# A change to a kernel

A Trainium2 kernel in raw Bass. Each change is traced through the code before it is run; then its result is given, and at the end why.

## The inputs

From the reference program:

~~~python
kernel_name = 'mk_xattn_seq_d2_seqx_r2_f9e0b3'
~~~

The reference program's inputs, by name, type and shape:

~~~text
x: float32 [64, 256, 512]
ctx_512: float32 [64, 256, 256]
L0_xattn_Wq: float32 [512, 512]
L0_xattn_bq: float32 [512]
L0_xattn_Wk: float32 [256, 512]
L0_xattn_bk: float32 [512]
L0_xattn_Wv: float32 [256, 512]
L0_xattn_bv: float32 [512]
L0_xattn_Wo: float32 [512, 512]
L0_xattn_bo: float32 [512]
L1_xattn_Wq: float32 [512, 512]
L1_xattn_bq: float32 [512]
L1_xattn_Wk: float32 [256, 512]
L1_xattn_bk: float32 [512]
L1_xattn_Wv: float32 [256, 512]
L1_xattn_bv: float32 [512]
L1_xattn_gamma: float32 [512]
L1_xattn_beta: float32 [512]
~~~

## The kernel

This version passes the check below. Parts that the changes do not touch are left out, as marked.

~~~python
import concourse.bass as bass
from concourse import mybir
from contextlib import ExitStack
P = 128
NSEQ, S, D, L = 64, 256, 512, 256
H = 512
PAIRS = NSEQ // 2
DT, LT, HT, ST = D // P, L // P, H // P, S // P
# ... lines 9 to 26 stand in the diff
        return (self.last if last else self.body).index(name)
    def number(self, name, i, last=False):
        if i is None:
            return self.index(name, i, last)
# ... lines 31 to 38 stand in the diff
    x_v = x.rearrange("(n s) (p q) d -> n p s (q d)", s=2, q=ST)
    c_v = ctxt.rearrange("(n s) (p q) d -> n p s (q d)", s=2, q=ST)
    o_v = out.rearrange("(n s) (p q) d -> n p s (q d)", s=2, q=ST)
    with ExitStack() as stack:
        def sb(name, shape, dt=f32):
            return stack.enter_context(nc.sbuf_tensor(name, shape, dt))
        def split(name, shape):
            return [sb(name + "_hi", shape, f32r), sb(name + "_lo", shape, f32r)]
        def sem(name):
            return stack.enter_context(nc.semaphore(name))
# ... lines 49 to 64 stand in the diff
        half = sb("half", [P, 2 * ST])
        X = sb("X", [P, 2 * ST, D])
        R = [sb(f"R{n}", [P, 2 * ST, D]) for n in range(2)]
# ... lines 68 to 77 stand in the diff
        yT = split("yT", [P, 2, DT, S])
        E1 = sb("E1", [P, 2 * ST, S])
        w = split("w", [P, 2, ST, S])
        wcT = split("wcT", [P, 2, LT, S])
        srow = sb("srow", [P, 2, S], f32r)
        nmax0, Z0, rz0 = sb("nmax0", [P, 4]), sb("Z0", [P, 4]), sb("rz0", [P, 4])
        nmax1, Z1, rz1 = sb("nmax1", [P, 4]), sb("Z1", [P, 4]), sb("rz1", [P, 4])
        stats = sb("stats", [P, 4, 6])
        msum = sb("msum", [P, 4, 2])
# ... lines 87 to 93 stand in the diff
        su_full = sem("su_full")
        su_act, su_dve = sem("su_act"), sem("su_dve")
# ... lines 96 to 104 stand in the diff
        R_set = sem("R_set")
        mv_set = sem("mv_set")
        norm_set = sem("norm_set")
        Y_set = sem("Y_set")
        Y_mul = sem("Y_mul")
        Y_done = sem("Y_done")
        Cs_hi = sem("Cs_hi")
        norm_step = sem("norm_step")
        rz0_set = sem("rz0_set")
        ln_step = sem("ln_step")
        XS = X[:, :, :].rearrange("p a b -> p (a b)")
        WqN = R[0][:, :, :]
        WqT = R[1][:, :, :]
        WkN = E0[:, :, :].rearrange("p a b -> p (a b)").rearrange("p (t n) -> p t n", t=LT)
        WkT = E1[:, :, :]
# ... lines 120 to 125 stand in the diff
            return ap.bitcast(f32)
        @block.sync
        def _(sp):
            def rows(a):
# ... lines 130 to 134 left out
            sp.wait_ge(su_full, 6)
            sp.dma_start(WqN, rows(Wq1)).then_inc(w_in[4], 16)
            sp.dma_start(WkN, rows(Wk1)).then_inc(w_in[5], 16)
            sp.wait_ge(su_full, 8)
            sp.dma_start(WvN, rows(Wv1)).then_inc(w_in[6], 16)
            sp.wait_ge(su_dve, 13)
            sp.dma_start(C[:, :, :].rearrange("p (s q) l -> p s (q l)", s=2), c_v[0]).then_inc(c_in, 16)
            sp.wait_ge(su_full, 13)
            sp.dma_start(X[:, :, :].rearrange("p (s q) d -> p s (q d)", s=2), x_v[0]).then_inc(x_in, 16)
            def load(n):
                first = isinstance(n, int) and n == 1
# ... lines 146 to 162 left out
        def _(pe):
            def product(dst, stat, mov, k, first=True):
                for t in range(k):
                    for n, (a, b) in enumerate(((0, 0), (0, 1), (1, 0))):
                        last = nc.tensor.matmul(dst, stat(a, t), mov(b, t), start=(first and t == 0 and n == 0),
                                                stop=(t == k - 1 and n == 2))
                return last
# ... lines 170 to 206 left out
            last.then_inc(su_full, 1)
# ... lines 208 to 210 left out
            last.then_inc(su_full, 1)
            pe.wait_ge(su_dve, 10)
            pe.wait_ge(w_in[4], 16)
            for h in range(HT):
                transposes(bank[h], [WqN[:, d, h::HT] for d in range(DT)]).then_inc(su_full, 1)
            pe.wait_ge(w_in[5], 16)
            for h in range(0, HT, 2):
                transposes(bank[4 + h // 2], [WkN[:, l, k::HT] for k in (h, h + 1)
# ... lines 219 to 233 stand in the diff
                k = ring.number(name, i, last)
                if not (isinstance(k, int) and k < 2):
                    pe.wait_ge(free, k - 1)
            def tp(name, i, last, src):
                take(TP, name, i, last, tp_free)
                transposes(tp_bank[TP.bank(name, i, last)], src).then_inc(tp_full, 1)
            def tp_ready(name, i, last):
                pe.wait_ge(tp_free, TP.number(name, i, last) + 1)
            def pj_ready(name, i, last):
                pe.wait_ge(pj_free, PJ.number(name, i, last) + 1)
            def cT_(l, i):
                tp(f"cT{l}", i, False, [C[:, r, l * P:(l + 1) * P] for r in range(4)])
            def xT_(d, i):
                tp(f"xT{d}", i, False, [X[:, r, d * P:(d + 1) * P] for r in range(4)])
            def u_(l, i):
# ... lines 249 to 278 stand in the diff
                for l in range(LT):
                    done = product(pj_bank[PJ.bank(name, i, last)][:, l * S:(l + 1) * S],
                                   lambda a, t: Cs[par][a][:, 2 * s + t, l * P:(l + 1) * P],
                                   lambda b, t: PT[b][:, s, t, :], ST)
                done.then_inc(pj_full, 1)
            def out_(r, i, last):
                s, q = divmod(r, ST)
                if q == 0:
                    pj_ready("P" + "ab"[s], i, last)
# ... lines 288 to 309 stand in the diff
                take(PJ, name, i, last, pj_free)
                for l in range(LT):
                    done = product(pj_bank[PJ.bank(name, i, last)][:, l * S:(l + 1) * S],
                                   lambda a, t: Cs[par][a][:, 2 * s + t, l * P:(l + 1) * P],
                                   lambda b, t: w[b][:, s, t, :], ST)
# ... lines 315 to 320 stand in the diff
                    for b in range(2):
                        done = nc.tensor.matmul(dst, pick[:, :], w[b][:, s, t, :], start=(t == 0 and b == 0),
                                                stop=(t == ST - 1 and b == 1))
                done.then_inc(tp_full, 1)
            def pred_(r, i, last):
                s, q = divmod(r, ST)
                if q == 0:
                    pj_ready("w" + "ab"[s], i, last)
                    tp_ready("s" + "ab"[s], i, last)
                take(OT, f"pred{r}", i, last, ot_free)
                dst = ot_bank[OT.bank(f"pred{r}", i)][:, :]
# ... lines 332 to 340 stand in the diff
            pe.wait_ge(x_in, 16)
            for d in range(DT):
                xT_(d, None)
# ... lines 344 to 397 stand in the diff
                body(2 * j, 0, False)
                body(2 * j + 1, 1, False)
            body(PAIRS - 2, 0, False)
            body(PAIRS - 1, 1, True)
        @block.scalar
        def _(act):
            def copy(dst, src, **kw):
                return nc.scalar.activation(dst, src, ACT.Copy, **kw)
            for n, v in enumerate((bq0, bv0, bk1)):
                act.dma_start(bcol[:, n, :], v.rearrange("(p t) -> p t", p=P)).then_inc(b_in, 16)
# ... lines 408 to 410 left out
            for h in range(HT):
                act.wait_ge(su_full, h + 1)
                copy(WqT[:, h, :], bank[h][:, :]).then_inc(su_act, 1)
            act.wait_ge(su_full, 10)
            for n in range(2):
                copy(A0[0][:, 2 * n:2 * n + 2, :], bank[n][:, :].rearrange("p (a b) -> p a b", a=2),
                     scale=SCALE).then_inc(su_act, 1)
            act.wait_ge(su_full, 12)
            copy(Bv[0][:, 0, :], bank[4][:, :])
            copy(Bv[0][:, 1, :], bank[5][:, :]).then_inc(su_act, 1)
            for h in range(HT):
                act.wait_ge(su_full, 14 + h)
# ... lines 423 to 431 stand in the diff
                copy(dst, tp_bank[TP.bank(name, i, last)][:, cols]).then_inc(tp_hi, 1)
            def pj(name, i, last, dst, bias=None):
                k = PJ.number(name, i, last)
                act.wait_ge(pj_full, k + 1)
                src = pj_bank[PJ.bank(name, i, last)][:, :]
                if bias is None:
# ... lines 438 to 453 stand in the diff
                    r = 2 * s + m
                    done = copy(w[0][:, s, m, :], E1[:, r, :], scale=rz1[:, r:r + 1])
                done.then_inc(w_hi, 1)
            def s_(s, i, last):
                tp("s" + "ab"[s], i, last, srow[:, s, :], slice(0, S))
            def normalise(r, i, par):
                if r == 0:
                    act.wait_ge(norm_set, i + 1)
                    if not (isinstance(i, int) and i == 0):
                        act.wait_ge(y_out, 16 * i)
                nc.scalar.activation(Y[:, r, :], R[par][:, r, :], ACT.Identity, bias=nmr[:, r:r + 1],
                                     scale=rstd[:, r:r + 1]).then_inc(Y_set, 1)
            def context(i, par):
                act.wait_ge(c_in, 16 * i + 16)
# ... lines 468 to 481 stand in the diff
                tp(f"yT{'ab'[s]}{n}", i, last, yT[0][:, s, 2 * n:2 * n + 2, :].rearrange("p a b -> p (a b)"))
            act.wait_ge(b_in, 7 * 16)
            for r in (0, 32):
                copy(bvK[r:r + 1, :], bv1_b[r:r + 1, :])
            copy(w[0][64:65, :, :, :].rearrange("p a b c -> p (a b c)")[:, 0:D], bv1_b[64:65, :]
                 ).then_inc(su_act, 1)
# ... lines 488 to 515 stand in the diff
                yT_(0, 1, i, last)
                if not last:
# ... lines 518 to 544 stand in the diff
                body(2 * j, 0, False)
                body(2 * j + 1, 1, False)
            body(PAIRS - 2, 0, False)
# ... lines 548 to 551 left out
        def _(dve):
# ... lines 553 to 559 left out
            nc.vector.memset(ones_f[:, :], 1.0).then_inc(su_dve, 1)
# ... lines 561 to 565 left out
            dve.wait_ge(su_dve, 1)
# ... lines 567 to 569 left out
            for h in range(0, HT, 2):
                dve.wait_ge(su_full, 7 + h // 2)
                nc.vector.tensor_copy(WvT[:, h:h + 2, :], bank[6 + h // 2][:, :].rearrange(
                    "p (a b) -> p a b", a=2)).then_inc(su_dve, 1)
            for n in range(2):
                dve.wait_ge(su_act, 5 + n)
                nc.vector.scalar_tensor_tensor(
                    A0[1][:, 2 * n:2 * n + 2, :].rearrange("p a b -> p (a b)"), bank[n][:, :], SCALE,
                    fp(A0[0][:, 2 * n:2 * n + 2, :].rearrange("p a b -> p (a b)")),
                    ALU.mult, ALU.subtract).then_inc(su_dve, 1)
            dve.wait_ge(su_full, 11)
            nc.vector.tensor_scalar(c0[:, :], bank[2][:, 0:LT], SCALE, None, ALU.mult).then_inc(su_dve, 1)
            dve.wait_ge(su_act, 7)
# ... lines 583 to 602 stand in the diff
                                    ALU.subtract).then_inc(su_dve, 1)
            dve.wait_ge(su_dve, 17)
            def tp(name, i, last, dst, hi):
                dve.wait_ge(tp_hi, TP.number(name, i, last) + 1)
                minus(dst, tp_bank[TP.bank(name, i, last)][:, :], hi).then_inc(tp_free, 1)
            def pj(name, i, last, dst, hi, bias=None):
                dve.wait_ge(pj_hi, PJ.number(name, i, last) + 1)
                src = pj_bank[PJ.bank(name, i, last)][:, :]
                if bias is None:
                    minus(dst, src, hi).then_inc(pj_free, 1)
# ... lines 613 to 633 stand in the diff
                name = "s" + "ab"[s]
                dve.wait_ge(tp_hi, TP.number(name, i, last) + 1)
                minus(srow[32:33, s, :], tp_bank[TP.bank(name, i, last)][32:33, 0:S], srow[32:33, s, :]
                      ).then_inc(tp_free, 1)
            def yT_(s, n, i, last):
# ... lines 639 to 646 stand in the diff
                    dve.wait_ge(R_set, i + 1)
                    dve.wait_ge(rz0_set, i + 1)
                dve.wait_ge(ot_full, OT.number(f"out{r}", i, last) + 1)
# ... lines 650 to 657 stand in the diff
                for m in range(ST):
                    r = 2 * s + m
                    done = nc.vector.scalar_tensor_tensor(w[1][:, s, m, :], E1[:, r, :], rz1[:, r:r + 1],
                                                          fp(w[0][:, s, m, :]), ALU.mult, ALU.subtract)
                done.then_inc(w_lo, 1)
            def x2(r, i, last, par):
                dve.wait_ge(ot_full, OT.number(f"pred{r}", i, last) + 1)
                nc.vector.tensor_tensor(R[par][:, r, :], ot_bank[OT.bank(f"pred{r}", i)][:, :],
                                        R[par][:, r, :], ALU.add).then_inc(ot_free, 1)
            def statistics(r, i, par):
                if r == 0:
                    dve.wait_ge(ot_free, 8 * i + 8)
                nc.vector.bn_stats(stats[:, r, :], R[par][:, r, :]).then_inc(ln_step, 1)
            def variances(i):
# ... lines 672 to 679 left out
                dve.wait_ge(ln_step, 6 * i + 6)
                if not (isinstance(i, int) and i == 0):
                    dve.wait_ge(norm_set, i)
# ... lines 683 to 750 stand in the diff
                body(2 * j, 0, False)
                body(2 * j + 1, 1, False)
            body(PAIRS - 2, 0, False)
# ... lines 754 to 758 left out
        def _(pool):
# ... lines 760 to 763 left out
            def context(i, par):
                pool.wait_ge(Cs_hi, i + 1)
                nc.gpsimd.tensor_tensor(Cs[par][1][:, :, :], C[:, :, :], fp(Cs[par][0][:, :, :]),
                                        ALU.subtract).then_inc(Cs_set, 1)
            def residual(i, par, first=False):
# ... lines 769 to 771 left out
                for r in range(4):
                    done = nc.gpsimd.tensor_tensor(R[par][:, r, :], X[:, r, :], c1_b[:, :], ALU.add)
# ... lines 774 to 779 left out
            def finish(i):
                for r in range(5):
# ... lines 782 to 785 left out
                    if r > 0:
                        pool.wait_ge(Y_mul, 4 * i + r)
                        done = nc.gpsimd.tensor_tensor(Y[:, r - 1, :], Y[:, r - 1, :], beta_b[:, :], ALU.add)
                done.then_inc(Y_done, 1)
            def body(i, par, first=False):
# ... lines 791 to 826 left out
~~~

## The check

Each version is built for the chip and then run in the instruction-level simulator with its race detector on. The run must end, and the outputs must be finite and agree with the reference within bounds. A version can fail by a data race, a semaphore race, a deadlock, NaN or inf, wrong values, a read of memory that it has not written, or a refusal by the build. The simulator fills memory that was never written with NaN and refuses most reads of bytes that still belong to an earlier tile.

## Change 1, to the kernel above

~~~diff
--- before.py
+++ after.py
@@ -9,18 +9,16 @@
 W = 2 * S
 SCALE = float(H) ** -0.5
 EPS = 1e-6
-TP_BODY = ["PTa", "PTb", "cT0", "cT1", "xT0", "xT1", "xT2", "xT3", "yTa0", "yTa1", "yTb0", "yTb1",
-           "sa", "sb"]
-PJ_BODY = ["G2", "G3", "Pa", "Pb", "u0", "u1", "wa", "G0", "wb", "G1"]
-SC_BODY = ["S1a", "S1b", "S0a", "S0b"]
+TP_BODY = ["cT0", "cT1", "xT0", "xT1", "xT2", "xT3", "yTa0", "yTa1", "yTb0", "ga", "yTb1", "gb",
+           "sa", "PTa", "sb", "PTb"]
+PJ_BODY = ["Pa", "Pb", "u0", "va", "u1", "vb", "wa", "wb"]
 OT_BODY = ["out0", "out1", "out2", "out3", "pred0", "pred1", "pred2", "pred3"]
-TP_FRONT = ["cT0", "cT1", "xT0", "xT1", "xT2", "xT3"]
-PJ_FRONT = ["u0", "u1", "G0", "G1"]
-SC_FRONT = ["S0a", "S0b"]
+TP_FRONT = ["cT0", "cT1", "xT0", "xT1", "xT2", "xT3", "PTa", "PTb"]
+PJ_FRONT = ["u0", "u1"]
 class Ring:
     def __init__(self, front, body):
         self.front, self.body = front, body
-        self.last = [n for n in body if n not in front or n in ("G2", "G3")]
+        self.last = [n for n in body if n not in front]
     def index(self, name, i, last):
         if i is None:
             return self.front.index(name)
@@ -31,8 +29,9 @@
         return i * len(self.body) + (len(self.front) + self.index(name, i, last))
     def bank(self, name, i, last=False):
         return self.index(name, i, last) % 2
-TP, PJ, SC, OT = (Ring(TP_FRONT, TP_BODY), Ring(PJ_FRONT, PJ_BODY), Ring(SC_FRONT, SC_BODY),
-                  Ring([], OT_BODY))
+TP, PJ, OT = Ring(TP_FRONT, TP_BODY), Ring(PJ_FRONT, PJ_BODY), Ring([], OT_BODY)
+def following(i):
+    return 0 if i is None else i + 1
 def build(nc, x, ctxt, Wq0, bq0, Wk0, Wv0, bv0, Wo0, bo0, Wq1, Wk1, bk1, Wv1, bv1, gamma, beta, out):
     f32, f32r = mybir.dt.float32, mybir.dt.float32r
     ALU, ACT, AX = mybir.AluOpType, mybir.ActivationFunctionType, mybir.AxisListType
@@ -49,16 +48,15 @@
         ident = sb("ident", [P, P])
         A0 = split("A0", [P, DT, L])
         Bv = split("Bv", [P, LT, D])
-        A1T = split("A1T", [P, LT, D])
+        A1 = split("A1", [P, DT, L])
         V1 = split("V1", [P, LT, D])
         pick = sb("pick", [P, P], f32r)
         pick_f = sb("pick_f", [P, P])
         ones_f = sb("ones_f", [P, P])
         bvK = sb("bvK", [P, D], f32r)
         c0 = sb("c0", [P, LT])
-        g1 = sb("g1", [P, DT])
+        g1_b = sb("g1_b", [P, D])
         c1_b = sb("c1_b", [P, D])
-        bv1_b = sb("bv1_b", [P, D])
         gamma_b = sb("gamma_b", [P, D])
         beta_b = sb("beta_b", [P, D])
         bcol = sb("bcol", [P, 3, HT])
@@ -68,10 +66,13 @@
         Y = sb("Y", [P, 2 * ST, D])
         C = sb("C", [P, 2 * ST, L])
         Cs = [split(f"C{n}", [P, 2 * ST, L]) for n in range(2)]
-        cT = split("cT", [P, LT, W])
+        cTs = [split(f"cT{n}", [P, LT, W]) for n in range(2)]
         xT = split("xT", [P, DT, W])
         uT = split("uT", [P, LT, W])
-        G = split("G", [P, DT, W])
+        vT = split("vT", [P, 2, LT, S])
+        gx = sb("gx", [P, D])
+        gcol = sb("gcol", [P, 4])
+        gT = sb("gT", [P, 2, S])
         E0 = sb("E0", [P, 2 * ST, S])
         PT = split("PT", [P, 2, ST, S])
         PcT = split("PcT", [P, 2, LT, S])
@@ -87,7 +88,8 @@
         mdif, msq, vin = (sb(n, [P, 4]) for n in ("mdif", "msq", "vin"))
         ve, rstd, nmu, nmr = (sb(n, [P, 4]) for n in ("ve", "rstd", "nmu", "nmr"))
         bank = [stack.enter_context(nc.psum_tensor(f"bank{n}", [P, 512], f32)) for n in range(8)]
-        tp_bank, pj_bank, sc_bank, ot_bank = bank[0:2], bank[2:4], bank[4:6], bank[6:8]
+        tp_bank, pj_bank, ot_bank = bank[0:2], bank[2:4], bank[6:8]
+        S0_bank, S1_bank = bank[4], bank[5]
         w_in = [sem(f"w_in{n}") for n in range(7)]
         b_in = sem("b_in")
         const_set = sem("const_set")
@@ -96,9 +98,11 @@
         x_in, c_in, y_out = sem("x_in"), sem("c_in"), sem("y_out")
         tp_full, tp_hi, tp_free = sem("tp_full"), sem("tp_hi"), sem("tp_free")
         pj_full, pj_hi, pj_free = sem("pj_full"), sem("pj_hi"), sem("pj_free")
-        sc_full, sc_free = sem("sc_full"), sem("sc_free")
         ot_full, ot_free = sem("ot_full"), sem("ot_free")
-        neg_max = sem("neg_max")
+        S0_full, neg_max0, E0_set = sem("S0_full"), sem("neg_max0"), sem("E0_set")
+        S1_full, neg_max1, E1_set = sem("S1_full"), sem("neg_max1"), sem("E1_set")
+        S1_sum = sem("S1_sum")
+        g_set = sem("g_set")
         rz1_set = sem("rz1_set")
         w_hi, w_lo = sem("w_hi"), sem("w_lo")
         Cs_set = sem("Cs_set")
@@ -120,6 +124,8 @@
         WvN = C[:, :, :].rearrange("p a b -> p (a b)").rearrange("p (t n) -> p t n", t=LT)
         WvT = XS[:, 0:HT * L].rearrange("p (t n) -> p t n", t=HT)
         WoN = Y[:, :, :]
+        bv1_b = gx
+        bkw = Y[:, 0, :].rearrange("p (t n) -> p t n", t=HT)
         bvw = XS[:, HT * L:HT * L + HT * P].rearrange("p (t n) -> p t n", t=HT)
         block = stack.enter_context(nc.Block())
         def fp(ap):
@@ -219,15 +225,16 @@
                                               for l in range(LT)]).then_inc(su_full, 1)
             pe.wait_ge(su_act, 11)
             pe.wait_ge(su_dve, 12)
-            for l in range(LT):
-                for h in range(HT):
-                    last = nc.tensor.matmul(bank[6 + l][:, :], WkT[:, h, l * P:(l + 1) * P], WqT[:, h, :],
-                                            start=(h == 0), stop=(h == HT - 1))
-            last.then_inc(su_full, 1)
-            for d in range(DT):
-                for h in range(HT):
-                    last = nc.tensor.matmul(bank[5][:, d:d + 1], WqT[:, h, d * P:(d + 1) * P],
-                                            bcol[:, 2, h:h + 1], start=(h == 0), stop=(h == HT - 1))
+            for d in range(0, DT, 2):
+                for k in (d, d + 1):
+                    for h in range(HT):
+                        last = nc.tensor.matmul(bank[6 + d // 2][:, (k - d) * L:(k - d + 1) * L],
+                                                WqT[:, h, k * P:(k + 1) * P], WkT[:, h, :],
+                                                start=(h == 0), stop=(h == HT - 1))
+                last.then_inc(su_full, 1)
+            for h in range(HT):
+                last = nc.tensor.matmul(bank[5][:, :], bkw[:, h, :], WqT[:, h, :],
+                                        start=(h == 0), stop=(h == HT - 1))
             last.then_inc(su_full, 1)
             pe.wait_ge(su_dve, 17)
             def take(ring, name, i, last, free):
@@ -249,30 +256,22 @@
                 take(PJ, f"u{l}", i, False, pj_free)
                 product(pj_bank[PJ.bank(f"u{l}", i)][:, :], lambda a, t: A0[a][:, t, l * P:(l + 1) * P],
                         lambda b, t: xT[b][:, t, :], DT).then_inc(pj_full, 1)
-            def G_(d, i, last):
-                take(PJ, f"G{d}", i, last, pj_free)
-                product(pj_bank[PJ.bank(f"G{d}", i, last)][:, :],
-                        lambda a, t: A1T[a][:, t, d * P:(d + 1) * P],
-                        lambda b, t: cT[b][:, t, :], LT).then_inc(pj_full, 1)
-            def S0_(s, i):
-                name = "S0" + "ab"[s]
-                take(SC, name, i, False, sc_free)
+            def S0_(s, i, par):
+                if i is not None or s > 0:
+                    pe.wait_ge(E0_set, 2 * following(i) + s)
                 for q in range(ST):
                     r = s * S + q * P
-                    last = product(sc_bank[SC.bank(name, i)][:, q * S:(q + 1) * S],
+                    last = product(S0_bank[:, q * S:(q + 1) * S],
                                    lambda a, t: uT[a][:, t, r:r + P],
-                                   lambda b, t: cT[b][:, t, s * S:(s + 1) * S], LT)
-                last.then_inc(sc_full, 1)
-            def PT_(s, i, last):
-                name = "PT" + "ab"[s]
-                if isinstance(i, int) and i == 0:
-                    pe.wait_ge(sc_free, SC.number("S0" + "ab"[s], None) + 1)
-                else:
-                    pe.wait_ge(sc_free, SC.number("S0" + "ab"[s], i - 1) + 1)
-                tp(name, i, last, [E0[:, 2 * s + q, k * P:(k + 1) * P] for k in range(ST) for q in range(ST)])
+                                   lambda b, t: cTs[par][b][:, t, s * S:(s + 1) * S], LT)
+                last.then_inc(S0_full, 1)
+            def PT_(s, i):
+                pe.wait_ge(E0_set, 2 * following(i) + (s + 1))
+                tp("PT" + "ab"[s], i, False,
+                   [E0[:, 2 * s + q, k * P:(k + 1) * P] for k in range(ST) for q in range(ST)])
             def Pc_(s, i, last, par):
                 name = "P" + "ab"[s]
-                tp_ready("PT" + "ab"[s], i, last)
+                tp_ready("PT" + "ab"[s], None if isinstance(i, int) and i == 0 else i - 1, False)
                 if s == 0:
                     pe.wait_ge(Cs_set, i + 1)
                 take(PJ, name, i, last, pj_free)
@@ -288,22 +287,32 @@
                 take(OT, f"out{r}", i, last, ot_free)
                 product(ot_bank[OT.bank(f"out{r}", i)][:, :], lambda a, t: PcT[a][:, s, t, q * P:(q + 1) * P],
                         lambda b, t: Bv[b][:, t, :], LT).then_inc(ot_full, 1)
-            def yT_(s, n, i, last):
+            def yT_(s, n, i, last, par):
                 pe.wait_ge(ot_free, OT.number(f"out{2 * s + 1}", i, last) + 1)
-                tp(f"yT{'ab'[s]}{n}", i, last, [R_(i, last)[:, 2 * s + q, d * P:(d + 1) * P]
+                tp(f"yT{'ab'[s]}{n}", i, last, [R[par][:, 2 * s + q, d * P:(d + 1) * P]
                                                 for d in (2 * n, 2 * n + 1) for q in range(ST)])
-            def S1_(s, i, last):
-                name = "S1" + "ab"[s]
+            def g_(s, i, last):
+                pe.wait_ge(g_set, 4 * i + (2 * s + 2))
+                tp("g" + "ab"[s], i, last, [gcol[:, r:r + 1].to_broadcast([P, P]) for r in (2 * s, 2 * s + 1)])
+            def v_(s, i, last):
+                name = "v" + "ab"[s]
                 tp_ready(f"yT{'ab'[s]}1", i, last)
-                take(SC, name, i, last, sc_free)
-                if s == 0:
-                    pj_ready("G3", i, last)
+                take(PJ, name, i, last, pj_free)
+                for l in range(LT):
+                    done = product(pj_bank[PJ.bank(name, i, last)][:, l * S:(l + 1) * S],
+                                   lambda a, t: A1[a][:, t, l * P:(l + 1) * P],
+                                   lambda b, t: yT[b][:, s, t, :], DT)
+                done.then_inc(pj_full, 1)
+            def S1_(s, i, last, par):
+                pj_ready("v" + "ab"[s], i, last)
+                if not (isinstance(i, int) and i == 0 and s == 0):
+                    pe.wait_ge(S1_sum, 2 * i + s)
                 for m in range(ST):
                     c = s * S + m * P
-                    done = product(sc_bank[SC.bank(name, i, last)][:, m * S:(m + 1) * S],
-                                   lambda a, t: G[a][:, t, c:c + P],
-                                   lambda b, t: yT[b][:, s, t, :], DT)
-                done.then_inc(sc_full, 1)
+                    done = product(S1_bank[:, m * S:(m + 1) * S],
+                                   lambda a, t: cTs[par][a][:, t, c:c + P],
+                                   lambda b, t: vT[b][:, s, t, :], LT)
+                done.then_inc(S1_full, 1)
             def wc_(s, i, last, par):
                 name = "w" + "ab"[s]
                 pe.wait_ge(w_lo, 2 * i + (s + 1))
@@ -315,6 +324,7 @@
                 done.then_inc(pj_full, 1)
             def s_(s, i, last):
                 name = "s" + "ab"[s]
+                pe.wait_ge(w_lo, 2 * i + (s + 1))
                 take(TP, name, i, last, tp_free)
                 dst = tp_bank[TP.bank(name, i, last)][:, 0:S]
                 for t in range(ST):
@@ -332,9 +342,6 @@
                 nc.tensor.matmul(dst, srow[:, s, q * P:(q + 1) * P], bvK[:, :], start=True, stop=False)
                 product(dst, lambda a, t: wcT[a][:, s, t, q * P:(q + 1) * P],
                         lambda b, t: V1[b][:, t, :], LT, first=False).then_inc(ot_full, 1)
-            R_now = [None]
-            def R_(i, last):
-                return R_now[0]
             pe.wait_ge(c_in, 16)
             cT_(0, None)
             cT_(1, None)
@@ -344,54 +351,55 @@
             tp_ready("xT3", None, False)
             u_(0, None)
             u_(1, None)
-            G_(0, None, False)
-            G_(1, None, False)
             pj_ready("u1", None, False)
-            S0_(0, None)
-            S0_(1, None)
+            S0_(0, None, 0)
+            S0_(1, None, 0)
+            PT_(0, None)
+            PT_(1, None)
             def body(i, par, last):
-                R_now[0] = R[par]
-                PT_(0, i, last)
-                G_(2, i, last)
-                PT_(1, i, last)
-                G_(3, i, last)
+                Pc_(0, i, last, par)
                 if not last:
                     pe.wait_ge(c_in, 16 * i + 32)
                     cT_(0, i)
-                Pc_(0, i, last, par)
+                Pc_(1, i, last, par)
                 if not last:
                     cT_(1, i)
-                Pc_(1, i, last, par)
-                if not last:
                     pe.wait_ge(x_in, 16 * i + 32)
                 for r in range(4):
+                    out_(r, i, last)
                     if not last:
                         xT_(r, i)
-                    out_(r, i, last)
-                yT_(0, 0, i, last)
-                yT_(0, 1, i, last)
+                yT_(0, 0, i, last, par)
+                yT_(0, 1, i, last, par)
                 if not last:
                     tp_ready("xT3", i, last)
                     u_(0, i)
-                yT_(1, 0, i, last)
-                S1_(0, i, last)
-                yT_(1, 1, i, last)
+                yT_(1, 0, i, last, par)
+                v_(0, i, last)
+                g_(0, i, last)
+                yT_(1, 1, i, last, par)
                 if not last:
                     u_(1, i)
-                S1_(1, i, last)
+                S1_(0, i, last, par)
+                v_(1, i, last)
+                g_(1, i, last)
+                if not last:
+                    pj_ready("u1", i, last)
+                    S0_(0, i, 1 - par)
+                s_(0, i, last)
+                S1_(1, i, last, par)
                 wc_(0, i, last, par)
                 if not last:
-                    pj_ready("u1", i, last)
-                    S0_(0, i)
-                    S0_(1, i)
-                    G_(0, i, last)
-                s_(0, i, last)
+                    S0_(1, i, 1 - par)
+                    PT_(0, i)
+                pred_(0, i, last)
                 wc_(1, i, last, par)
                 s_(1, i, last)
-                if not last:
-                    G_(1, i, last)
-                for r in range(4):
-                    pred_(r, i, last)
+                pred_(1, i, last)
+                if not last:
+                    PT_(1, i)
+                pred_(2, i, last)
+                pred_(3, i, last)
             body(0, 0, False)
             body(1, 1, False)
             with pe.Fori(1, PAIRS // 2 - 1) as j:
@@ -423,9 +431,10 @@
                 copy(WqT[:, h, :], bank[h][:, :]).then_inc(su_act, 1)
             act.wait_ge(w_in[6], 16)
             copy(V1[0][:, :, :], WvN).then_inc(su_act, 1)
-            act.wait_ge(su_full, 20)
-            for l in range(LT):
-                copy(A1T[0][:, l, :], bank[6 + l][:, :], scale=SCALE).then_inc(su_act, 1)
+            for n in range(2):
+                act.wait_ge(su_full, 20 + n)
+                copy(A1[0][:, 2 * n:2 * n + 2, :], bank[6 + n][:, :].rearrange("p (a b) -> p a b", a=2),
+                     scale=SCALE).then_inc(su_act, 1)
             def tp(name, i, last, dst, cols=slice(0, 512)):
                 k = TP.number(name, i, last)
                 act.wait_ge(tp_full, k + 1)
@@ -438,16 +447,20 @@
                     copy(dst, src).then_inc(pj_hi, 1)
                 else:
                     nc.scalar.activation(dst, src, ACT.Identity, bias=bias).then_inc(pj_hi, 1)
-            def exps(layer, s, i, last):
-                name = f"S{layer}" + "ab"[s]
-                E, Z, nmax = (E0, Z0, nmax0) if layer == 0 else (E1, Z1, nmax1)
-                act.wait_ge(neg_max, SC.number(name, i, last) + 1)
+            def exps0(s, i):
+                act.wait_ge(neg_max0, 2 * following(i) + (s + 1))
                 for q in range(ST):
                     r = 2 * s + q
-                    done = nc.scalar.activation(E[:, r, :],
-                                                sc_bank[SC.bank(name, i, last)][:, q * S:(q + 1) * S],
-                                                ACT.Exp, bias=nmax[:, r:r + 1], accum_out=Z[:, r:r + 1])
-                done.then_inc(sc_free, 1)
+                    done = nc.scalar.activation(E0[:, r, :], S0_bank[:, q * S:(q + 1) * S],
+                                                ACT.Exp, bias=nmax0[:, r:r + 1], accum_out=Z0[:, r:r + 1])
+                done.then_inc(E0_set, 1)
+            def exps1(s, i):
+                act.wait_ge(neg_max1, 2 * i + (s + 1))
+                for m in range(ST):
+                    r = 2 * s + m
+                    done = nc.scalar.activation(E1[:, r, :], E1[:, r, :],
+                                                ACT.Exp, bias=nmax1[:, r:r + 1], accum_out=Z1[:, r:r + 1])
+                done.then_inc(E1_set, 1)
             def w_(s, i):
                 act.wait_ge(rz1_set, 2 * i + (s + 1))
                 for m in range(ST):
@@ -468,14 +481,16 @@
                 if not (isinstance(i, int) and i < 2):
                     act.wait_ge(pj_full, PJ.number("wb", i - 2) + 1)
                 copy(Cs[par][0][:, :, :], C[:, :, :]).then_inc(Cs_hi, 1)
-            def cT_(l, i):
-                tp(f"cT{l}", i, False, cT[0][:, l, :])
+            def cT_(l, i, par):
+                tp(f"cT{l}", i, False, cTs[par][0][:, l, :])
             def xT_(d, i):
                 tp(f"xT{d}", i, False, xT[0][:, d, :])
             def u_(l, i):
                 pj(f"u{l}", i, False, uT[0][:, l, :], c0[:, l:l + 1])
-            def G_(d, i, last):
-                pj(f"G{d}", i, last, G[0][:, d, :], g1[:, d:d + 1])
+            def v_(s, i, last):
+                pj("v" + "ab"[s], i, last, flat(vT[0], s))
+            def g_(s, i, last):
+                tp("g" + "ab"[s], i, last, gT[:, s, 0:P], slice(0, P))
             def flat(t, s):
                 return t[:, s, :, :].rearrange("p a b -> p (a b)")
             def yT_(s, n, i, last):
@@ -488,28 +503,23 @@
             context(0, 0)
             act.wait_ge(su_dve, 17)
             for l in range(LT):
-                cT_(l, None)
+                cT_(l, None, 0)
             for d in range(DT):
                 xT_(d, None)
             u_(0, None)
             u_(1, None)
-            G_(0, None, False)
-            G_(1, None, False)
-            exps(0, 0, None, False)
-            exps(0, 1, None, False)
+            exps0(0, None)
+            exps0(1, None)
+            tp("PTa", None, False, flat(PT[0], 0))
+            tp("PTb", None, False, flat(PT[0], 1))
             def body(i, par, last, first=False):
-                tp("PTa", i, last, flat(PT[0], 0))
-                G_(2, i, last)
-                tp("PTb", i, last, flat(PT[0], 1))
-                G_(3, i, last)
-                if not last:
-                    cT_(0, i)
                 pj("Pa", i, last, flat(PcT[0], 0))
                 if not last:
-                    cT_(1, i)
+                    cT_(0, i, 1 - par)
+                pj("Pb", i, last, flat(PcT[0], 1))
+                if not last:
+                    cT_(1, i, 1 - par)
                     context(i + 1, 1 - par)
-                pj("Pb", i, last, flat(PcT[0], 1))
-                if not last:
                     for d in range(DT):
                         xT_(d, i)
                 yT_(0, 0, i, last)
@@ -518,27 +528,33 @@
                     u_(0, i)
                 yT_(1, 0, i, last)
                 if not first:
-                    for r in range(3):
-                        normalise(r, i - 1, 1 - par)
-                exps(1, 0, i, last)
+                    normalise(0, i - 1, 1 - par)
+                    normalise(1, i - 1, 1 - par)
+                v_(0, i, last)
+                g_(0, i, last)
                 yT_(1, 1, i, last)
+                if not first:
+                    normalise(2, i - 1, 1 - par)
+                    normalise(3, i - 1, 1 - par)
+                if not last:
+                    u_(1, i)
+                exps1(0, i)
                 w_(0, i)
-                if not last:
-                    u_(1, i)
-                if not first:
-                    normalise(3, i - 1, 1 - par)
-                exps(1, 1, i, last)
+                v_(1, i, last)
+                g_(1, i, last)
+                if not last:
+                    exps0(0, i)
+                s_(0, i, last)
+                exps1(1, i)
                 pj("wa", i, last, flat(wcT[0], 0))
                 w_(1, i)
                 if not last:
-                    exps(0, 0, i, last)
-                    G_(0, i, last)
-                    exps(0, 1, i, last)
-                s_(0, i, last)
+                    exps0(1, i)
+                    tp("PTa", i, last, flat(PT[0], 0))
                 pj("wb", i, last, flat(wcT[0], 1))
                 s_(1, i, last)
                 if not last:
-                    G_(1, i, last)
+                    tp("PTb", i, last, flat(PT[0], 1))
             body(0, 0, False, True)
             body(1, 1, False)
             with act.Fori(1, PAIRS // 2 - 1) as j:
@@ -583,20 +599,24 @@
             minus(Bv[1][:, 0, :], bank[4][:, :], Bv[0][:, 0, :])
             minus(Bv[1][:, 1, :], bank[5][:, :], Bv[0][:, 1, :]).then_inc(su_dve, 1)
             dve.wait_ge(su_full, 13)
-            nc.vector.tensor_tensor(c1_b[:, :], bank[3][:, :], c1_b[:, :], ALU.add).then_inc(su_dve, 1)
+            nc.vector.tensor_tensor(c1_b[:, :], bank[3][:, :], c1_b[:, :], ALU.add)
+            for h in range(HT):
+                last = nc.vector.tensor_scalar(bkw[:, h, :], ones_f[:, :], bcol[:, 2, h:h + 1], None, ALU.mult)
+            last.then_inc(su_dve, 1)
             for h in range(0, HT, 2):
                 dve.wait_ge(su_full, 18 + h // 2)
                 nc.vector.tensor_copy(WkT[:, h:h + 2, :], bank[4 + h // 2][:, :].rearrange(
                     "p (a b) -> p a b", a=2)).then_inc(su_dve, 1)
             dve.wait_ge(su_act, 12)
             minus(V1[1][:, :, :], WvN, V1[0][:, :, :]).then_inc(su_dve, 1)
-            for l in range(LT):
-                dve.wait_ge(su_act, 13 + l)
-                nc.vector.scalar_tensor_tensor(A1T[1][:, l, :], bank[6 + l][:, :], SCALE,
-                                               fp(A1T[0][:, l, :]), ALU.mult, ALU.subtract
-                                               ).then_inc(su_dve, 1)
-            dve.wait_ge(su_full, 21)
-            nc.vector.tensor_scalar(g1[:, :], bank[5][:, 0:DT], SCALE, None, ALU.mult).then_inc(su_dve, 1)
+            for n in range(2):
+                dve.wait_ge(su_act, 13 + n)
+                nc.vector.scalar_tensor_tensor(
+                    A1[1][:, 2 * n:2 * n + 2, :].rearrange("p a b -> p (a b)"), bank[6 + n][:, :], SCALE,
+                    fp(A1[0][:, 2 * n:2 * n + 2, :].rearrange("p a b -> p (a b)")),
+                    ALU.mult, ALU.subtract).then_inc(su_dve, 1)
+            dve.wait_ge(su_full, 22)
+            nc.vector.tensor_scalar(g1_b[:, :], bank[5][:, :], SCALE, None, ALU.mult).then_inc(su_dve, 1)
             dve.wait_ge(su_act, 15)
             nc.vector.tensor_tensor(bvK[64:65, :], bv1_b[64:65, :],
                                     fp(w[0][64:65, :, :, :].rearrange("p a b c -> p (a b c)")[:, 0:D]),
@@ -613,21 +633,33 @@
                 else:
                     nc.vector.scalar_tensor_tensor(dst, src, bias, fp(hi), ALU.add, ALU.subtract
                                                    ).then_inc(pj_free, 1)
-            def maxima(layer, s, i, last):
-                name = f"S{layer}" + "ab"[s]
-                dve.wait_ge(sc_full, SC.number(name, i, last) + 1)
-                nmax = nmax0 if layer == 0 else nmax1
-                nc.vector.tensor_reduce(nmax[:, 2 * s:2 * s + 2],
-                                        sc_bank[SC.bank(name, i, last)][:, :].rearrange("p (a b) -> p a b", a=ST),
-                                        AX.X, ALU.max, negate=True).then_inc(neg_max, 1)
-            def cT_(l, i):
-                tp(f"cT{l}", i, False, cT[1][:, l, :], cT[0][:, l, :])
+            def negated_maxima(dst, s, src):
+                return nc.vector.tensor_reduce(dst[:, 2 * s:2 * s + 2], src, AX.X, ALU.max, negate=True)
+            def maxima0(s, i):
+                dve.wait_ge(S0_full, 2 * following(i) + (s + 1))
+                negated_maxima(nmax0, s, S0_bank[:, :].rearrange("p (a b) -> p a b", a=ST)
+                               ).then_inc(neg_max0, 1)
+            def maxima1(s, i):
+                dve.wait_ge(S1_full, 2 * i + (s + 1))
+                for m in range(ST):
+                    done = nc.vector.tensor_tensor(E1[:, 2 * s + m, :], S1_bank[:, m * S:(m + 1) * S],
+                                                   gT[:, s, :], ALU.add)
+                done.then_inc(S1_sum, 1)
+                dve.wait_ge(S1_sum, 2 * i + (s + 1))
+                negated_maxima(nmax1, s, E1[:, 2 * s:2 * s + 2, :]).then_inc(neg_max1, 1)
+            def cT_(l, i, par):
+                tp(f"cT{l}", i, False, cTs[par][1][:, l, :], cTs[par][0][:, l, :])
             def xT_(d, i):
                 tp(f"xT{d}", i, False, xT[1][:, d, :], xT[0][:, d, :])
             def u_(l, i):
                 pj(f"u{l}", i, False, uT[1][:, l, :], uT[0][:, l, :], c0[:, l:l + 1])
-            def G_(d, i, last):
-                pj(f"G{d}", i, last, G[1][:, d, :], G[0][:, d, :], g1[:, d:d + 1])
+            def v_(s, i, last):
+                pj("v" + "ab"[s], i, last, flat(vT[1], s), flat(vT[0], s))
+            def g_(s, i, last):
+                name = "g" + "ab"[s]
+                dve.wait_ge(tp_hi, TP.number(name, i, last) + 1)
+                nc.vector.tensor_copy(gT[:, s, P:S], tp_bank[TP.bank(name, i, last)][:, P:S]
+                                      ).then_inc(tp_free, 1)
             def flat(t, s):
                 return t[:, s, :, :].rearrange("p a b -> p (a b)")
             def s_(s, i, last):
@@ -639,8 +671,7 @@
                 tp(f"yT{'ab'[s]}{n}", i, last, *[yT[a][:, s, 2 * n:2 * n + 2, :].rearrange(
                     "p a b -> p (a b)") for a in (1, 0)])
             def P_inv(i):
-                sums = SC.number("S0b", None) if isinstance(i, int) and i == 0 else SC.number("S0b", i - 1)
-                dve.wait_ge(sc_free, sums + 1)
+                dve.wait_ge(E0_set, 2 * i + 2)
                 nc.vector.reciprocal(rz0[:, :], Z0[:, :]).then_inc(rz0_set, 1)
             def x1(r, i, last, par):
                 if r == 0:
@@ -650,8 +681,14 @@
                 nc.vector.scalar_tensor_tensor(R[par][:, r, :], ot_bank[OT.bank(f"out{r}", i)][:, :],
                                                rz0[:, r:r + 1], R[par][:, r, :], ALU.mult, ALU.add
                                                ).then_inc(ot_free, 1)
+            def dot(r, i, last, par):
+                dve.wait_ge(ot_free, OT.number(f"out{r}", i, last) + 1)
+                if not (isinstance(i, int) and i == 0 and r == 0):
+                    dve.wait_ge(g_set, 4 * i + r)
+                nc.vector.scalar_tensor_tensor(gx[:, :], R[par][:, r, :], 1.0, g1_b[:, :], ALU.mult, ALU.mult,
+                                               accum_out=gcol[:, r:r + 1]).then_inc(g_set, 1)
             def w_inv(s, i, last):
-                dve.wait_ge(sc_free, SC.number("S1" + "ab"[s], i, last) + 1)
+                dve.wait_ge(E1_set, 2 * i + (s + 1))
                 nc.vector.reciprocal(rz1[:, 2 * s:2 * s + 2], Z1[:, 2 * s:2 * s + 2]).then_inc(rz1_set, 1)
             def w_(s, i):
                 dve.wait_ge(w_hi, 2 * i + (s + 1))
@@ -683,68 +720,74 @@
                 nc.vector.tensor_tensor(ve[:, :], vin[:, :], msq[:, :], ALU.add)
                 nc.vector.tensor_scalar(nmu[:, :], msum[:, :, 0], -0.5, None, ALU.mult).then_inc(mv_set, 1)
             for l in range(LT):
-                cT_(l, None)
+                cT_(l, None, 0)
             for d in range(DT):
                 xT_(d, None)
             u_(0, None)
             u_(1, None)
-            G_(0, None, False)
-            G_(1, None, False)
-            maxima(0, 0, None, False)
-            maxima(0, 1, None, False)
+            maxima0(0, None)
+            maxima0(1, None)
+            tp("PTa", None, False, flat(PT[1], 0), flat(PT[0], 0))
+            tp("PTb", None, False, flat(PT[1], 1), flat(PT[0], 1))
             def body(i, par, last, first=False):
-                tp("PTa", i, last, flat(PT[1], 0), flat(PT[0], 0))
-                G_(2, i, last)
-                tp("PTb", i, last, flat(PT[1], 1), flat(PT[0], 1))
                 P_inv(i)
                 if not first:
                     statistics(0, i - 1, 1 - par)
-                G_(3, i, last)
-                if not last:
-                    cT_(0, i)
+                pj("Pa", i, last, flat(PcT[1], 0), flat(PcT[0], 0))
+                if not last:
+                    cT_(0, i, 1 - par)
                 if not first:
                     statistics(1, i - 1, 1 - par)
-                pj("Pa", i, last, flat(PcT[1], 0), flat(PcT[0], 0))
-                if not last:
-                    cT_(1, i)
+                pj("Pb", i, last, flat(PcT[1], 1), flat(PcT[0], 1))
+                if not last:
+                    cT_(1, i, 1 - par)
                 if not first:
                     statistics(2, i - 1, 1 - par)
-                pj("Pb", i, last, flat(PcT[1], 1), flat(PcT[0], 1))
                 for r in range(4):
+                    x1(r, i, last, par)
                     if not last:
                         xT_(r, i)
-                    x1(r, i, last, par)
-                    if r == 1 and not first:
+                    if r == 0 and not first:
                         statistics(3, i - 1, 1 - par)
+                    if r > 0:
+                        dot(r - 1, i, last, par)
                 yT_(0, 0, i, last)
+                dot(3, i, last, par)
                 yT_(0, 1, i, last)
                 if not first:
                     variances(i - 1)
                 if not last:
                     u_(0, i)
                 yT_(1, 0, i, last)
-                maxima(1, 0, i, last)
+                v_(0, i, last)
+                g_(0, i, last)
+                yT_(1, 1, i, last)
+                if not last:
+                    u_(1, i)
+                maxima1(0, i)
                 w_inv(0, i, last)
-                yT_(1, 1, i, last)
                 w_(0, i)
-                if not last:
-                    u_(1, i)
-                maxima(1, 1, i, last)
+                v_(1, i, last)
+                g_(1, i, last)
+                if not last:
+                    maxima0(0, i)
+                s_(0, i, last)
+                maxima1(1, i)
                 w_inv(1, i, last)
                 pj("wa", i, last, flat(wcT[1], 0), flat(wcT[0], 0))
                 if not last:
-                    maxima(0, 0, i, last)
+                    maxima0(1, i)
                 w_(1, i)
                 if not last:
-                    maxima(0, 1, i, last)
-                    G_(0, i, last)
-                s_(0, i, last)
+                    tp("PTa", i, last, flat(PT[1], 0), flat(PT[0], 0))
+                x2(0, i, last, par)
                 pj("wb", i, last, flat(wcT[1], 1), flat(wcT[0], 1))
                 s_(1, i, last)
-                if not last:
-                    G_(1, i, last)
-                for r in range(4):
-                    x2(r, i, last, par)
+                x2(1, i, last, par)
+                if not last:
+                    tp("PTb", i, last, flat(PT[1], 1), flat(PT[0], 1))
+                x2(2, i, last, par)
+                x2(3, i, last, par)
             body(0, 0, False, True)
             body(1, 1, False)
             with dve.Fori(1, PAIRS // 2 - 1) as j:
~~~

### Trace

1. The hunks in order.
 - Rings: TP_BODY has 16 names, with ga, gb added and PTa, PTb among the last four. PJ_BODY has 8. TP_FRONT has 8 and PJ_FRONT has 2. The SC ring is removed and `following` is added.
 - Buffers: A1T becomes A1, g1 becomes g1_b, cT becomes the double-buffered cTs, and G is removed. vT, gx, gcol, gT are added. `bv1_b = gx` and `bkw = Y[:, 0, :]` are aliases.
 - PSUM: banks 4 and 5 become S0_bank and S1_bank. New semaphores are S0_full, neg_max0, E0_set, S1_full, neg_max1, E1_set, S1_sum, g_set.
 - PE: setup products, then S0_, PT_, Pc_, g_, v_, S1_, s_ and a new body order.
 - ACT: A1 copies, exps0, exps1, v_, g_ and body order.
 - DVE: bkw, A1, g1_b, maxima0, maxima1, v_, g_, dot and body order.

2. Setup counts. PE increments su_full at 20 and 21 (banks 6 and 7), then 22 (bank 5). ACT waits `su_full, 20 + n` and DVE waits 22. On su_dve, the c1_b increment moves onto the last bkw write, still number 10. Then WkT 11 and 12, V1 13, A1 14 and 15, g1_b 16, bvK 17, which agrees with `wait_ge(su_dve, 17)`. On su_act: V1 12, A1 13 and 14, bvK 15. Banks 6 and 7 each hold two groups one after the other at disjoint columns. The second start clears bits, not data, so the sums stay.

3. Aliases. bkw is 4 x 128 = 512 floats, one row block of Y. DVE writes it after su_full 13, and PE reads it after su_dve 12. Y is next written by `normalise` in body 1, behind the whole first pair. Does gx destroy bv1_b early? ACT reads bv1_b before su_act 15, DVE waits for that, and dot comes after su_dve 17. The DVE wait on b_in before reading bcol would be in omitted lines; nothing is concluded from it. R[1] holds WqT until su_full 22. Its residual uses X of pair 1, and that load must replace an X which PE transposes only after setup; the load's own wait is omitted.

4. Space in bytes per partition. The large tensors add to 206 KiB: the four weight splits 32, ident, pick, pick_f and ones_f 2, bvK, g1_b, c1_b, gamma and beta 10, X 8, R 16, Y 8, C 4, Cs 16, cTs 16, xT 16, uT 8, vT 8, gx 2, gT 2, E0 4, PT 8, PcT 8, yT 16, E1 4, w 8, wcT 8, srow 2. That is 210944 bytes, plus 424 for the small ones, 211368. About 208 KiB is usable. It fits.

5. Ring order. PE issues cT0, cT1, xT0..3, yTa0, yTa1, yTb0, ga, yTb1, gb, sa, PTa, sb, PTb, which is TP_BODY. PJ is Pa, Pb, u0, va, u1, vb, wa, wb. ACT and DVE use the same orders. In the last pair, TP is the eight yT, g and s names, PJ is Pa, Pb, va, vb, wa, wb. Front lengths 8 and 2 are even, so bank parity agrees with the numbers. For i = 0, ga is number 8 + 9 = 17 and bank 1; yTb1 is 18 and bank 0.

6. Deadlock by hand, i = 0. S0a for pair 1 waits E0_set >= 2, given by the front. DVE reaches maxima0(0) after w_(0), v_(1) and g_(1). PE has issued S1a, vb and gb by then. wc0 and sa wait w_lo >= 1, which DVE gives before v_(1). S1b waits S1_sum >= 1. PTa waits E0_set >= 3, from exps0(0), which ACT issues before `s_(0)`. No cycle appears, and the middle trips repeat with i added. The last omits S0, PT, u, cT and xT on all three engines alike.

7. Values. Before, S1[c, y] was the sum over d of (A1T·c + g1)·y. Now cTs·vT gives c·A1·y, and gT adds g1·y for each column y. bkw gives every output partition the same dot with WqT, so g1_b is that row on all partitions. The broadcast gcol, transposed, puts the value of y along the columns, q by q. The softmax axis stays the free axis. This closes.

8. Same-engine use of gx and gcol. dot(r) reads R written by x1(r) on DVE and waits `ot_free` for it. It overwrites gx after `g_set, 4 * i + r`. PE waits g_set 2 or 4 before g_. These writes are fenced even with other DVE operations between them.

9. gT. ACT writes `gT[:, s, 0:P]`, and DVE waits tp_hi for it. DVE writes the other half: `tensor_copy(gT[:, s, P:S], ...)` with `.then_inc(tp_free, 1)`. The reader is DVE `tensor_tensor(E1[...], S1_bank[...], gT[:, s, :], ALU.add)` after `dve.wait_ge(S1_full, 2 * i + (s + 1))`. Does S1_full imply that the DVE copy finished? For i = 0, s = 0, that copy brings tp_free to 18.
 - PE after ga takes yTb1 (number 18) and waits tp_free >= 17, which is yTb0's release.
 - u1 (number 6) waits pj_free >= 5, which is u0's release.
 - S1_(0) waits `pj_ready("va")`, pj_free >= 6. DVE runs v_(0) before g_(0), so this does not cover the copy.
 - gb, number 19, would wait tp_free >= 18, but PE issues it after S1_(0).
 DVE's own waits between, tp_hi for yTb1 and pj_hi for u1, come from ACT and observe no later DVE release. No wait covers this write.

10. For s = 1, gb's copy brings tp_free to 20. sa, number 20, waits only 19. S1_(1) waits vb, whose DVE operation precedes g_(1), and S1_sum 1, also earlier. maxima0(0) waits S0_full, which PE gives with nothing beyond u1 and E0_set.

11. Is program order on DVE enough? The Trainium skill, in the VectorE perf modes page, says the DRAIN does not make a same-engine read-after-write safe and that the compiler treats such an edge as needing a semaphore. It also says one intervening DVE operation removed the stale read in measurement. Here yTb1 and u1 intervene, so silicon probably gives right data. The detector asks for ordering, though: the kernel fences c0 with `dve.wait_ge(su_dve, 17)` and E1 with S1_sum, and step 8 shows fences across intervening operations.

12. Remaining places. E1: DVE writes, S1_sum is waited, ACT exponentiates in place after neg_max1, and w_ follows rz1_set. cTs[1 - par] is rewritten a pair after S1b last read it. S0_bank and S1_bank are overwritten only after E0_set and S1_sum. P_inv waits E0_set 2i + 2 before reading Z0. These close.

13. Weighing: counts, space, banks, order and algebra close. The one open item is the DVE read of gT[:, s, P:S] after its own unwaited write, on every schedule and first in pair 0. The forecast is a data race report there. The remaining doubt is whether the detector accepts DVE program order with operations between.

Verdict before the run: it fails with a data race (chance of passing: 36 in 100).

### Result

The version failed with a data race.

~~~text
RaceCondition: Single-core race (core 0)
READ(gT) without proper synchronization with prior op WRITE(gT) which is DVE instruction #70, but this READ is only synchronized with DVE instructions through #69.
Prior Instruction I-3250 : DVE TensorCopy wait:S[tp_hi]>=18 out=[dt.float32@gT_set+128:[[512, 128], [1, 128]]] in=[dt.float32@bank1_set+128:[[512, 128], [1, 128]]]  update:S[tp_free]++1
Current Instruction I-3256 : DVE TensorTensor wait:S[S1_full]>=1 out=[dt.float32@E1_set:[[1024, 128], [1, 256]]] in=[dt.float32@bank5_set:[[512, 128], [1, 256]], dt.float32@gT_set:[[512, 128], [1, 256]]] op=AluOpType.add 
~~~

## Trying a fix

Step 9 found this fault: write I-3250 (DVE #70) is the ga copy into gT[:, 0, P:S], and read I-3256 is ordered only through #69. `maxima1` must wait for that copy's `tp_free` count, 18 here; the same wait serves gb.

~~~diff
--- before.py
+++ after.py
@@ -640,5 +640,6 @@
                 negated_maxima(nmax0, s, S0_bank[:, :].rearrange("p (a b) -> p a b", a=ST)
                                ).then_inc(neg_max0, 1)
-            def maxima1(s, i):
+            def maxima1(s, i, last):
+                dve.wait_ge(tp_free, TP.number("g" + "ab"[s], i, last) + 1)
                 dve.wait_ge(S1_full, 2 * i + (s + 1))
                 for m in range(ST):
@@ -765,5 +766,5 @@
                 if not last:
                     u_(1, i)
-                maxima1(0, i)
+                maxima1(0, i, last)
                 w_inv(0, i, last)
                 w_(0, i)
@@ -773,5 +774,5 @@
                     maxima0(0, i)
                 s_(0, i, last)
-                maxima1(1, i)
+                maxima1(1, i, last)
                 w_inv(1, i, last)
                 pj("wa", i, last, flat(wcT[1], 0), flat(wcT[0], 0))
~~~

The copy's own increment is counted before either read of `gT`, for both sequences and, through `last`, in the shorter final ring. The awaited increment precedes the wait on DVE, so no cycle arises. Increments beyond the count come from later DVE operations, a pattern `dot` already uses on `ot_free`. No space or count changes. The main risk is a second fault later in the pair, hidden until now; the printed buffers show none. Chance of passing: 84 in 100.

The patched version passed the check.

The run confirms that the wait removes the reported race and that no second fault was hidden behind it; the patched version was not run on a chip. The patch cures the fault: both calls of `maxima1` now wait for a count that includes the copy's release. It gives up no part of the change and no printed overlap with another engine, since DVE waits for its own earlier release. The printed lines show no further place to mend.

## Why change 1 failed

The rule comes from the message: a DVE read needs a wait or an explicit drain that covers the earlier DVE write, and program order is not enough. Before the change no gT existed: DVE took the maxima straight from the bank that PE had filled, after `sc_full`. On a chip, by the VectorE skill page's measurements, the DVE operations in between would likely have made the read correct (not run).

The trace in hindsight. The forecast was right. Step 9 decided it, and its thresholds recount correctly: `tp_free` 17, where 18 was needed, and `pj_free` 5 and 6, both reached by DVE operations that precede the copy. Step 11 separated chip behaviour from the checker's demand.

The result settles the doubt in step 13: the detector does not accept DVE program order, even with operations between. Step 10's second place, the gb copy of the last pair, was not reached by the failing run. The patched version waits there too, so no run tested that place alone.

Step 3 left the bcol wait and the X load's wait to omitted lines. The patched version passed with those lines unchanged, in the simulator.

To carry over. When a change lets one engine write a buffer that the same engine later reads, find the wait or explicit drain that covers the write. Compare the wait's value with what another engine's signal really carries, since a signal that depends only on earlier releases does not cover the write.
